# A change to a kernel

A Trainium2 kernel in raw Bass. Each change is traced through the code before it is run; then its result is given, and at the end why.

## The inputs

From the reference program:

~~~python
kernel_name = 'mk_gnn_resnorm_d4_gnn_r32_20a787'
~~~

The reference program's inputs, by name, type and shape:

~~~text
x: float32 [6250, 64]
src: int32 [100000]
dst: int32 [100000]
edge_attr_32: float32 [100000, 32]
edge_type_2: int32 [100000]
L0_gnn_relation_emb: float32 [2, 64]
L0_gnn_att_w: float32 [128, 1]
L0_gnn_att_b: float32 [1]
L0_gnn_W_w: float32 [64, 64]
L0_gnn_W_b: float32 [64]
L1_gnn_W_std: float32 [64, 64]
L1_gnn_a_src_std: float32 [64]
L1_gnn_a_dst_std: float32 [64]
L1_gnn_b_std: float32 [64]
L1_gnn_W_skip: float32 [128, 64]
L1_gnn_a_src_skip: float32 [64]
L1_gnn_a_dst_skip: float32 [64]
L1_gnn_b_skip: float32 [64]
L2_gnn_Wq: float32 [64, 64]
L2_gnn_bq: float32 [64]
L2_gnn_Wk: float32 [64, 64]
L2_gnn_bk: float32 [64]
L2_gnn_Wf: float32 [64, 64]
L2_gnn_bf: float32 [64]
L3_gnn_Wq: float32 [3, 64, 64]
L3_gnn_Wk: float32 [3, 64, 64]
L3_gnn_Wv: float32 [3, 64, 64]
L3_gnn_Wo: float32 [3, 64, 64]
L3_gnn_We: float32 [3, 32, 4]
L3_gnn_Wem: float32 [3, 160, 32]
L3_gnn_bem: float32 [3, 32]
L3_gnn_gn: float32 [3, 64]
L3_gnn_bn: float32 [3, 64]
L3_gnn_ge: float32 [3, 32]
L3_gnn_be: float32 [3, 32]
~~~

## The kernel

This version passes the check below. Parts that the changes do not touch are left out, as marked.

~~~python
from contextlib import ExitStack, contextmanager
import math
import numpy as np
import concourse.bass as bass
from concourse import mybir
F32 = mybir.dt.float32
I32 = mybir.dt.int32
BF16 = mybir.dt.bfloat16
F32R = mybir.dt.float32r
ALU = mybir.AluOpType
ACT = mybir.ActivationFunctionType
AX = mybir.AxisListType
# ... lines 13 to 16 left out
K = 28
CHUNKS = 28
KT = K * CHUNKS
EP = P * KT
LOOPS = CHUNKS // 2
BIG = 1.0e30
REP = 4
# ... lines 24 to 27 left out
class Link:
    def __init__(self, eng, sem, base=0):
        self.eng, self.sem, self.base, self.n = eng, sem, base, 0
    def __call__(self, ins):
        self.n += 1
        ins.then_inc(self.sem, 1)
        self.eng.wait_ge(self.sem, self.base + self.n)
# ... lines 35 to 47 left out
def views(piece, shapes):
    out, at = {}, 0
    for name, shape in shapes.items():
# ... lines 51 to 54 left out
        elif len(shape) == 4:
            ap = ap.rearrange("p (a b c) -> p a b c", b=shape[2], c=shape[3])
        elif len(shape) == 5:
# ... lines 58 to 102 left out
def edge_rows_after(dram, n):
    return dram[n:EP + n, :].rearrange("(p k) w -> p k w", p=P)
def offset(ap):
    return bass.IndirectOffsetOnAxis(ap=ap, axis=0)
# ... lines 107 to 121 left out
def start(nc, g, a):
    with phase(nc) as ph:
# ... lines 124 to 126 left out
        later.update(pairs)
        later["b_rows"] = ph.sbuf("b_rows", [P, 2, K, D])[:]
# ... lines 129 to 131 left out
        g.before, g.after = ph.sbuf("before", [P, P]), ph.sbuf("after", [P, P])
        ph.now = ph.block(drained=False)
        ready = prepare(nc, g, a, ph, banks, work, halves, later["b_rows"])
        layer0_edges(nc, g, a, ph, banks, later, ready)
def prepare(nc, g, a, ph, banks, tiles, halves, b_rows):
# ... lines 137 to 209 left out
    def _(gp):
# ... lines 211 to 216 left out
        for k in range(K):
            gp.indirect_dma_start(b_rows[:, 0, k, :], None, g.d_x[:, :],
# ... lines 219 to 221 left out
    def _(v):
# ... lines 223 to 238 left out
        with v.Fori(0, LOOPS) as t:
            for b in range(2):
                cols = bass.ds((2 * t + b) * K, K)
                v.wait_ge(s["onehot_used"][b], t + 1)
                nc.vector.tensor_tensor(lo_hot[:, b], iota_w[:], mid(lo_b[:, cols], P), ALU.is_equal)
                nc.vector.tensor_tensor(hi_hot[:, b], iota_w[:, 0:C, :], mid(hi_b[:, cols], C),
# ... lines 245 to 280 left out
        table_row(g.src[:, 0:KT], src_i[:], lo_i[:], lo_f[:], hi_f[:])
        link(nc.vector.memset(g.src[:, KT:], 0))
# ... lines 283 to 298 left out
        link(nc.vector.scalar_tensor_tensor(g.key[:], typ_i[:], float(NP), g.src[:, 0:KT], ALU.mult, ALU.add))
# ... lines 300 to 318 left out
    def _(pe):
# ... lines 320 to 323 left out
        with pe.Fori(0, LOOPS) as t:
# ... lines 325 to 347 left out
def layer0_edges(nc, g, a, ph, banks, tiles, ready):
# ... lines 349 to 353 left out
    s = ph.signals("pool_steps spread_link dve_link keys_f keys_turned pairs_ready  sums_copied "
                   "zeros_set b_turned x_spread seed_taken loaded shifted exp_done",
                   "b_loaded spread_done added0 added1 added2 added3 idx_ready pairs_used")
    b_rows, pairs, earlier, sums = (tiles[n] for n in "b_rows pairs earlier sums".split())
    b_f = ph.sbuf("b_f", [P, 2, D, K])
# ... lines 359 to 361 left out
    idx = ph.sbuf("idx", [P, 2, K], I32)
# ... lines 363 to 376 left out
    def _(sp):
# ... lines 378 to 380 left out
        with sp.Fori(0, LOOPS) as t:
            for b in range(2):
                cols = bass.ds((2 * t + b) * K, K)
                sp.wait_ge(s["b_turned"], 2 * t + b + 1)
                sp.dma_start(b_rows[:, 1 - b], edge_rows_after(g.d_b64, K)[:, cols, :]).then_inc(s["b_loaded"][1 - b], 16)
    @block.vector
    def _(v):
# ... lines 388 to 405 left out
        with v.Fori(0, LOOPS) as t:
            for b in range(2):
                chunk = 2 * t + b
                link = Link(v, s["dve_link"], chunk * LINKS)
                cols = bass.ds(chunk * K, K)
                v.wait_ge(s["pairs_used"][b], t + 1)
                nc.vector.tensor_copy(key_f[:, b], g.key[:, cols]).then_inc(s["keys_f"], 1)
# ... lines 413 to 419 left out
                v.wait_ge(s["b_turned"], chunk + 2)
                first = b_f[:, b, :, 0]
                link(nc.vector.scalar_tensor_tensor(first, g.seed[:, 0:D], g.same[:, bass.ds(chunk * K, 1)], first,
                                                    ALU.mult, ALU.add))
                for f0, f1 in SPREAD:
                    part = flat(b_f[:, b, f0:f1, :])
                    last = nc.vector.tensor_tensor_scan(part, ps_same[b][:, 0:MASK_ROWS * K], part, 0.0,
                                                        ALU.mult, ALU.add)
                last.then_inc(s["spread_done"][b], 1)
                v.wait_ge(s["spread_done"][b], t + 1)
                nc.vector.tensor_copy(g.seed[:, 0:D], b_f[:, b, :, K - 1]).then_inc(s["seed_taken"], 1)
# ... lines 431 to 442 left out
                nc.vector.tensor_copy(idx[:, b], idx_f[:]).then_inc(s["idx_ready"][b], 1)
                assert link.n == LINKS, link.n
    @block.tensor
    def _(pe):
        for b in range(2):
            pe.sem_inc(s["pairs_used"][b], 1)
        with pe.Fori(0, LOOPS) as t:
            for b in range(2):
# ... lines 451 to 461 left out
                pe.wait_ge(s["spread_done"][b], t + 1)
                pe.wait_ge(s["sums_copied"], chunk + 1)
                for i, (k0, k1) in enumerate(SG):
                    for k in range(k0, k1):
                        mm = nc.tensor.matmul(ps_sum[:, i, (k - k0) * D:(k - k0 + 1) * D],
                                              pairs[:, b, k, :], b_f[:, b, :, k], start=True, stop=True)
                mm.then_inc(s["pairs_used"][b], 1)
    @block.scalar
    def _(act):
        act.sem_inc(s["sums_copied"], 1)
        act.sem_inc(s["b_turned"], 1)
        def turn_b(chunk, b, loads):
            nc.scalar.copy(mask_rows(ps_same[b])[:, :, 1:], mid(g.same[:, bass.ds(chunk * K + 1, K - 1)], MASK_ROWS))
            act.wait_ge(s["b_loaded"][b], 16 * loads)
            nc.scalar.copy(b_f[:, b], b_rows[:, b].rearrange("p k f -> p f k")).then_inc(s["b_turned"], 1)
# ... lines 477 to 480 left out
        nc.scalar.copy(b_f[:, 0], b_rows[:, 0].rearrange("p k f -> p f k")).then_inc(s["b_turned"], 1)
        with act.Fori(0, LOOPS) as t:
            for b in range(2):
                act.wait_ge(s["pairs_used"][1 - b], t + b + 1)
                act.wait_ge(s["seed_taken"], 2 * t + b + 1)
                turn_b(2 * t + b + 1, 1 - b, t + 1)
# ... lines 487 to 493 left out
    def _(gp):
# ... lines 495 to 504 left out
        with gp.Fori(0, LOOPS) as t:
            for b in range(2):
                chunk = 2 * t + b
                gp.wait_ge(s["idx_ready"][b], t + 1)
                gp.wait_ge(s["sums_copied"], chunk + 2)
                for k in range(K):
# ... lines 511 to 516 left out
                    gp.indirect_dma_start(g.d_acc[r][:, :], offset(idx[:, b, k:k + 1]), sums[:, b, k, :], None,
                                          compute_op=ALU.add).then_inc(added[b][r], 16)
        for r in range(REP):
            for b in range(2):
                gp.wait_ge(added[b][r], 16 * (PER * LOOPS + 1))
# ... lines 522 to 525 left out
COLS = {"gat": 7}
PICKED = max(COLS.values())
AHEAD = 2
STEPS = AHEAD + CHUNKS
# ... lines 530 to 537 left out
def edge_tiles(kind, update=False, clear=None, **_):
    X = COLS.get(kind, 0)
    H = NH if kind == "multi" else 1
    R = D + 2 * H
    TW = {"gat": D + 2, "dot": 2 * D, "multi": 2 * D + DE if update else 2 * D}[kind]
    BW = {"gat": 1, "dot": D, "multi": D + DE if update else D}[kind]
    EW = DE if kind == "multi" else 1
    tiles = dict(b_rows=[P, K, BW], b_f=[P, 2, BW, K], values=[P, 2, R, K], state=[P, K, R],
                 prod=[P, K, D if kind != "gat" else 1], e_rows=[P, 2, K, EW],
                 e_T=[P, K // 4 if kind == "multi" else 1, P], sq=[P, K, EW],
                 zeros=[P, 96])
    tiles.update(mx=[D + H, P + 1], sm=[D + H, P + 1], fac=[D + H, 2, P])
    if kind == "multi":
        tiles.update(em_rows=[P, 1, K, EW], em_out=[P, K, EW])
    if X:
        tiles.update(found=[P, max(EARLY, X - EARLY), TW, SET])
    return dict(rows=[P, 2, K, TW]), tiles
class Picks:
    def __init__(self, nc, ph, kind, ahead):
        X = self.X = COLS[kind]
        self.ahead, self.first = ahead, AHEAD - ahead
        self.s = ph.signals("hot_link hot_made keys_loaded cols_done cols_taken pair_link pairs_made", prefix="pick_")
# ... lines 560 to 562 left out
def step_keys(g, X, step):
    return g.d_key[bass.ds((step - 1) * X * P, X * P)].partition_broadcast(P)
def load_first_keys(nc, g, sp, pk):
    sp.dma_start(pk.keys[:], step_keys(g, pk.X, pk.first + 1)).then_inc(pk.s["keys_loaded"], 16)
def one_hots(nc, g, act, pk, n, place, first=False):
    if not first:
        act.wait_ge(pk.s["cols_done"], pk.X * (n - 2))
    act.wait_ge(pk.s["keys_loaded"], 16 * n)
# ... lines 571 to 575 left out
    X = pk.X
# ... lines 577 to 592 left out
def edges(nc, g, ph, banks, rows, tiles, ready, kind, pk=None, a=None, update=False, clear=None, ahead=0):
    H = NH if kind == "multi" else 1
    FZ = D + H
    R = FZ + H
    table = {"gat": g.d_t66, "dot": g.d_t128, "multi": g.d_t160 if update else g.d_t128}[kind]
    TW = table.shape[1]
    v0 = TW - D if kind != "gat" else 0
    k0 = TW - 2 * D
    spread = {"gat": g.d_b1, "dot": g.d_b64, "multi": g.d_b96 if update else g.d_b64}[kind]
    BW = spread.shape[1]
    seed0 = D + 1 if kind == "gat" else 0
# ... lines 604 to 608 left out
    wide_rows = kind != "gat"
    MR = SPREAD_ROWS if wide_rows else 1
    PARTS = 1
# ... lines 612 to 620 left out
    X = COLS.get(kind, 0)
    KG = K - X
    s = ph.signals("pool_steps sp_steps we_read state_init dve_link logits_done exps_done loaded e_turned e_copied "
                   "we_product we_ready em_copied norm_filled pre_ready gelu_done centred squared var_ready rooted tail_saved "
                   "b_loaded b_turned spread_done mask_ready q_first q_done carried em_first em_spread factors_wide states_done states_turned zeros_set "
                   "states_half tails_wide tails_turned join_link tails_shifted tails_exp tails_joined tails_given stored "
                   "first_link",
                   "idx_ready e_loaded gathered rows_used e_ready e_stored em_loaded em_stored", "edge_")
    rows = rows["rows"]
    b_rows, b_f, values, state, prod, e_rows, e_T, sq, zeros = (
        tiles[n] for n in "b_rows b_f values state prod e_rows e_T sq zeros".split())
    idx = ph.sbuf("idx", [P, 2, K], I32)
    given = ph.sbuf("given", [P, FZ])
    carry = ph.sbuf("carry", [P, D]) if kind != "gat" else None
    maxima = ph.sbuf("maxima", [P, H, K + 1])
    logits = ph.sbuf("logits", [P, H, K])
    factors = ph.sbuf("factors", [P, 2, H, K])
    first_f = ph.sbuf("first_f", [P, H])
    stat = ph.sbuf("stat", [P, 2, K])
    if multi:
        w_cat = ph.sbuf("w_cat", [P, 16 + P])
        we_rows = ph.sbuf("we_rows", [P, K, NH])
        gs = ph.sbuf("gs", [P, 2, DE])
    prime = ph.sbuf("prime", [1, 5])
    wide = ph.sbuf("tail_maxima", [P, FZ])
    mx, sm, fac = (tiles[n] for n in "mx sm fac".split())
    if X:
        picks, keys, hot, member, found = pk.s, pk.keys[:], pk.hot, pk.member, tiles["found"]
        AH, AT = pk.ahead, pk.first
        ps_cols = [banks[:, i % RING, 0:SET * TW] for i in range(X)]
    ps_eT, ps_em, ps_both, ps_same, ps_w, ps_keep = (
        banks[:, 0], banks[:, 1:3], banks[:, 1:4], banks[:, 5, 256:], banks[:, 5], banks[:, 6:8])
    ps_q = banks[:, 4, 0:HEAD_ROWS * K]
    q_rows = ps_q.rearrange("p (f k) -> p f k", k=K)
    same_w = ps_same[:, 0:MR * K].rearrange("p (f k) -> p f k", k=K)
    weights = ps_w[:, 0:H * K].rearrange("p (h k) -> p h k", k=K)
    keep_z = ps_w[:, H * K:2 * H * K].rearrange("p (h k) -> p h k", k=K)
    keep = flat(ps_keep)[:, 0:(H * FR if multi else FR) * K].rearrange("p (f k) -> p f k", k=K)
    ps_t, ps_b = banks[:, 3, 0:2 * P], banks[:, 3, 2 * P:2 * P + 2 * FZ]
    THIRDS = [(i, q, min(q + 3, G4)) for i, q in enumerate(range(0, G4, 3))]
    def product(i, q0, q1):
        return ps_both[:, i, 0:(q1 - q0) * (16 + P)].rearrange("p (q x) -> p q x", x=16 + P)
    em_rows, em_out = (tiles[n] for n in ("em_rows", "em_out")) if multi else (None, None)
    norm = ps_em.rearrange("p a x -> p (a x)")[:, 0:K * DE].rearrange("p (k f) -> p k f", f=DE)
    def e_columns(b, q):
# ... lines 666 to 677 stand in the diff
            sp.dma_start(w_cat[:], a["w_cat"]).then_inc(s["loaded"], 16)
            if not update:
                sp.dma_start(g.d_em[EP:EP + K, :], g.d_edge[0:K, :]).then_inc(s["em_stored"][1], 16)
            if update:
                sp.dma_start(gs[:], a["e_norm"].partition_broadcast(P)).then_inc(s["loaded"], 16)
        for n in range(2, AH + 4 if X else 2):
            sp.wait_ge(picks["hot_made"], n - 1)
            sp.dma_start(keys, step_keys(g, X, n + AT)).then_inc(picks["keys_loaded"], 16)
        if clear is not None:
            sp.wait_ge(s["zeros_set"], 1)
        sp.wait_ge(ready["spread_done"], 16 * C)
        if update:
            sp.dma_start(em_rows[:, 0], edge_rows(g.d_em)[:, 0:K, :]).then_inc(s["em_loaded"][0], 16)
        for c in range(2):
            if c:
                sp.wait_ge(s["b_turned"], c)
            sp.dma_start(b_rows[:], edge_rows(spread)[:, c * K:c * K + K, :]).then_inc(s["b_loaded"], 16)
        def one(t, b, more):
            chunk = 2 * t + b
            cols = bass.ds(chunk * K, K)
            if multi:
                if update:
# ... lines 700 to 708 stand in the diff
            if X and more:
                sp.sem_inc(s["sp_steps"], 1)
                sp.wait_ge(picks["hot_made"], chunk + AH + 3)
                sp.dma_start(keys, step_keys(g, X, chunk + AH + 4 + AT)).then_inc(picks["keys_loaded"], 16)
            if clear is not None:
                sp.dma_start(edge_rows(clear)[:, cols, :], mid(zeros[:], K)).then_inc(s["e_stored"][b], 16)
            if kind == "dot":
# ... lines 716 to 725 stand in the diff
    @block.gpsimd
    def _(gp):
        def gather(t, b, columns):
            gp.wait_ge(s["rows_used"][b], t + 1)
            gp.wait_ge(s["idx_ready"][b], t + 1)
            gp.sem_inc(s["pool_steps"], 1)
            for k in range(columns):
                gp.indirect_dma_start(rows[:, b, k, :], None, table[:, :],
                                      offset(idx[:, b, k:k + 1])).then_inc(s["gathered"][b], 16)
        if X:
            gather(0, 0, KG - X * AH)
            gather(0, 1, KG)
        with gp.Fori(1 if X else 0, LOOPS) as t:
            for b in range(2):
                gather(t, b, KG)
        gp.wait_ge(ready["spread_done"], 16 * C)
        gp.wait_ge(ready["seeded"], 16)
        gp.wait_ge(s["gathered"][0], 16 * (KG * LOOPS - (X * AH if X else 0)))
        gp.wait_ge(s["gathered"][1], 16 * KG * LOOPS)
    @block.scalar
    def _(act):
        def turn_e(n):
            for half, (q0, q1) in enumerate(HALVES):
                act.wait_ge(s["e_turned"], 2 * n + half + 1)
                nc.scalar.copy(flat(e_T[:, q0:q1, :]), ps_eT[:, 0:(q1 - q0) * P]).then_inc(s["e_copied"], 1)
        def widen_mask(start):
            nc.scalar.copy(same_w[:, :, 1:], mid(g.same[:, bass.ds(start + 1, K - 1)], MR)).then_inc(s["mask_ready"], 1)
        def copy_logits(chunk):
            act.wait_ge(s["we_product"], chunk + 1)
            for i, q0, q1 in THIRDS:
                cp = nc.scalar.copy(we_rows[:, 4 * q0:4 * q1, :].rearrange("p (q k) h -> p q (k h)", k=4),
                                    product(i, q0, q1)[:, :, 0:16])
            cp.then_inc(s["we_ready"], 1)
        def save_product(chunk, cols):
            act.wait_ge(s["em_stored"][0], 16 * (chunk + 1))
            for i, q0, q1 in THIRDS:
                cp = nc.scalar.copy(em_out[:, 4 * q0:4 * q1, :].rearrange("p (q k) f -> p q k f", k=4),
                                    product(i, q0, q1)[:, :, 16:].rearrange("p q (k f) -> p q k f", k=4))
            cp.then_inc(s["em_copied"], 1)
            act.wait_ge(s["em_copied"], chunk + 2)
            act.dma_start(edge_rows(g.d_em)[:, cols, :], em_out[:]).then_inc(s["em_stored"][0], 16)
        def turn_b(chunk, b):
            act.wait_ge(s["b_loaded"], 16 * (chunk + 1))
            nc.scalar.copy(b_f[:, b], b_rows[:].rearrange("p k f -> p f k")).then_inc(s["b_turned"], 1)
        act.dma_start(prime[0:1, 0:1], g.d_x[0:1, 0:1]).then_inc(s["stored"], 16)
        for n in range(2, AH + 3 if X else 2):
            one_hots(nc, g, act, pk, n, n % 2, n == 2)
            one_hots_end(nc, act, pk, n, n % 2)
        for b in range(2):
            if update:
                act.dma_start(prime[0:1, 2 + b:3 + b], g.d_x[0:1, 0:1]).then_inc(s["e_stored"][b], 16)
        if multi:
            act.dma_start(prime[0:1, 4:5], g.d_x[0:1, 0:1]).then_inc(s["em_stored"][0], 16)
        act.wait_ge(s["state_init"], 1)
        widen_mask(0)
        for b in range(2):
            turn_b(b, b)
# ... lines 783 to 789 stand in the diff
                turn_e(chunk)
            if update:
                act.wait_ge(s["pre_ready"], chunk + 1)
                nc.scalar.activation(norm, norm, ACT.Gelu_apprx_tanh).then_inc(s["gelu_done"], 1)
                act.wait_ge(s["centred"], chunk + 1)
                nc.scalar.activation(sq[:], norm, ACT.Square).then_inc(s["squared"], 1)
                act.wait_ge(s["var_ready"], chunk + 1)
                nc.scalar.activation(stat[:, 1], stat[:, 1], ACT.Sqrt).then_inc(s["rooted"], 1)
# ... lines 798 to 804 stand in the diff
                copy_logits(chunk)
            if X and more:
                one_hots(nc, g, act, pk, chunk + AH + 3, (b + AH + 1) % 2)
            act.wait_ge(s["logits_done"], chunk + 1)
            nc.scalar.activation(weights, factors[:, 1], ACT.Exp)
            if multi:
                nc.scalar.activation(keep_z[:, :, 1:], factors[:, 0, :, 1:], ACT.Exp)
            nc.scalar.activation(first_f[:], factors[:, 0, :, 0], ACT.Exp).then_inc(s["exps_done"], 1)
            for h in range(H):
                wide = nc.scalar.activation(keep[:, h * FR:(h + 1) * FR, 1:], mid(factors[:, 0, h, 1:], FR), ACT.Exp)
            wide.then_inc(s["factors_wide"], 1)
            if multi:
# ... lines 817 to 829 stand in the diff
            act.wait_ge(s["states_done"], chunk + 1)
            nc.scalar.copy(state[:, :, FA:], values[:, b, FA:, :].rearrange("p f k -> p k f")).then_inc(s["states_turned"], 1)
            act.wait_ge(s["states_turned"], chunk + 3)
            act.dma_start(edge_rows(states)[:, cols, :], state[:]).then_inc(s["stored"], 16)
        pairs(act, one)
        act.wait_ge(s["tails_shifted"], 1)
        nc.scalar.activation(flat(fac[:]), flat(fac[:]), ACT.Exp).then_inc(s["tails_exp"], 1)
        act.wait_ge(s["stored"], 16 * (CHUNKS + 1))
        for b in range(2):
            if update:
                act.wait_ge(s["e_stored"][b], 16 * (LOOPS + 1))
        if multi:
            act.wait_ge(s["em_stored"][0], 16 * (CHUNKS + 1))
    @block.tensor
    def _(pe):
        def columns(n, place, first=False):
            pe.wait_ge(picks["hot_made"], n)
            for i in range(X):
                if i >= RING:
                    pe.wait_ge(picks["cols_taken"], X * (n - 1) + i - RING + 1)
                elif not first:
                    last_user = max(x for x in range(X) if x % RING == i)
                    pe.wait_ge(picks["cols_taken"], X * (n - 2) + last_user + 1)
                for j in range(SETS):
                    for part in range(2):
                        mm = nc.tensor.matmul(ps_cols[i], hot[:, place, i, j, :], flat(g.pair[:, part, j]),
                                              start=(j, part) == (0, 0), stop=(j, part) == (SETS - 1, 1))
                mm.then_inc(picks["cols_done"], 1)
        if X:
            pe.wait_ge(picks["pairs_made"], SETS)
            columns(1, 1, True)
            for n in range(2, AH + 3):
                columns(n, n % 2)
            with pe.Fori(0, LOOPS - 1) as t:
                for b in range(2):
                    columns(2 * t + b + AH + 3, (b + AH + 1) % 2)
        def join_tails():
            pe.wait_ge(s["tails_wide"], 1)
            if multi:
                pe.wait_ge(s["em_copied"], CHUNKS + 1)
            nc.tensor.transpose(ps_t[0:FZ, 0:P], g.tail[:, 0:FZ], g.ident[:])
            nc.tensor.transpose(ps_t[0:FZ, P:2 * P], wide[:], g.ident[:]).then_inc(s["tails_turned"], 1)
            pe.wait_ge(s["tails_joined"], 1)
            nc.tensor.transpose(ps_b[:, 0:FZ], sm[:, 0:P], g.ident[0:FZ, 0:FZ])
            nc.tensor.transpose(ps_b[:, FZ:2 * FZ], mx[:, 0:P], g.ident[0:FZ, 0:FZ]).then_inc(s["tails_given"], 1)
# ... lines 875 to 877 left out
        pe.wait_ge(s["loaded"], 16 * (2 if update else 1))
        def turn(n, b):
            for half, (q0, q1) in enumerate(HALVES):
# ... lines 881 to 885 left out
                mm.then_inc(s["e_turned"], 1)
        def sums(chunk, b, round_):
            pe.wait_ge(s["em_copied"], chunk + 1)
            pe.wait_ge(s["em_spread"], chunk + 1)
            for i, (q0, q1) in enumerate(HALVES):
                nc.tensor.matmul(ps_em[:, i, 0:(q1 - q0) * P], g.ident[:],
                                 b_f[:, b, D:D + DE, 4 * q0:4 * q1].rearrange("p f k -> p k f"), start=True, stop=False)
            pe.wait_ge(s["em_loaded"][0], 16 * (chunk + 1))
# ... lines 894 to 902 left out
        with pe.Fori(0, LOOPS) as t:
            for b in range(2):
                chunk = 2 * t + b
                if update:
# ... lines 907 to 920 left out
    LINKS = {"gat": 6, "dot": 12, "multi": 17 if update else 11}[kind] + (3 if X else 0)
    @block.vector
    def _(v):
        def take(n, buf, at, i0, i1, link):
# ... lines 925 to 927 left out
            for i in range(i0, i1):
                v.wait_ge(picks["cols_done"], X * (n - 1) + i + 1)
                nc.vector.tensor_tensor(found[:, i - i0], ps_cols[i].rearrange("p (w c) -> p w c", c=SET),
                                        mid(member[:, i], TW), ALU.mult).then_inc(picks["cols_taken"], 1)
            v.wait_ge(picks["cols_taken"], X * (n - 1) + i1)
            link(nc.vector.tensor_reduce(rows[:, buf, at + i0:at + i1, :], found[:, 0:i1 - i0], AX.X, ALU.add))
        for b in range(2):
            nc.vector.tensor_copy(idx[:, b], g.src[:, b * K:b * K + K]).then_inc(s["idx_ready"][b], 1)
        for b in range(2):
            v.sem_inc(s["rows_used"][b], 1)
        if not X:
            v.wait_ge(ready["spread_done"], 16 * C)
# ... lines 940 to 953 left out
        if update:
            v.wait_ge(s["loaded"], 32)
        def spread_value(chunk, b, start, before):
            v.wait_ge(s["b_turned"], chunk + 1)
            first = b_f[:, b, :, 0]
            nc.vector.scalar_tensor_tensor(first, before, g.same[:, bass.ds(start, 1)], first,
                                           ALU.mult, ALU.add).then_inc(s["spread_done"], 1)
            v.wait_ge(s["spread_done"], 2 * chunk + 1)
            v.wait_ge(s["mask_ready"], chunk + 1)
            part = flat(b_f[:, b])
            nc.vector.tensor_tensor_scan(part, ps_same[:, 0:K], part, 0.0, ALU.mult, ALU.add).then_inc(s["spread_done"], 1)
        def first_q(chunk, b):
            v.wait_ge(s["b_turned"], chunk + 1)
            v.wait_ge(s["carried"], chunk + 1)
            first = b_f[:, b, 0:D, 0]
            nc.vector.scalar_tensor_tensor(first, carry[:], g.same[:, bass.ds(chunk * K, 1)], first,
# ... lines 970 to 972 left out
        def spread_q(b, i):
            for f0 in range(0, HEAD_ROWS, MR):
                last = nc.vector.tensor_tensor_scan(ps_q[:, f0 * K:(f0 + MR) * K], ps_same[:, 0:MR * K],
                                                    flat(b_f[:, b, i * HEAD_ROWS + f0:i * HEAD_ROWS + f0 + MR, :]),
                                                    0.0, ALU.mult, ALU.add)
            return last
        def product_q(G, i):
            f0, f1 = i * HEAD_ROWS, (i + 1) * HEAD_ROWS
            nc.vector.tensor_tensor(prod[:, :, f0:f1], G[:, :, k0 + f0:k0 + f1],
                                    q_rows.rearrange("p f k -> p k f"), ALU.mult)
            return nc.vector.tensor_copy(carry[:, f0:f1], q_rows[:, :, K - 1])
        def first_em(chunk, b, before):
            v.wait_ge(s["b_turned"], chunk + 1)
            first = b_f[:, b, D:, 0]
            nc.vector.scalar_tensor_tensor(first, before, g.same[:, bass.ds(chunk * K, 1)], first,
                                           ALU.mult, ALU.add).then_inc(s["em_first"], 1)
        def spread_em(chunk, b):
            v.wait_ge(s["em_first"], chunk + 1)
            v.wait_ge(s["mask_ready"], chunk + 1)
            for f0 in range(D, BW, MR):
                part = flat(b_f[:, b, f0:f0 + MR, :])
                last = nc.vector.tensor_tensor_scan(part, ps_same[:, 0:MR * K], part, 0.0, ALU.mult, ALU.add)
            last.then_inc(s["em_spread"], 1)
        if X:
            link = Link(v, s["first_link"])
            for n in range(1, AH + 1):
                at = KG - X * (AH + 1 - n)
                take(n, 0, at, 0, EARLY, link)
                take(n, 0, at, EARLY, X, link)
            take(AH + 1, 0, KG, 0, EARLY, link)
            v.wait_ge(ready["spread_done"], 16 * C)
            v.wait_ge(ready["seeded"], 16)
        if wide_rows:
            nc.vector.tensor_copy(carry[:], g.seed[:, 0:D]).then_inc(s["carried"], 1)
        else:
            spread_value(0, 0, 0, g.seed[:, seed0:seed0 + BW])
        if update:
            first_em(0, 0, g.seed[:, D:BW])
            spread_em(0, 0)
        if X:
            take(AH + 1, 0, KG, EARLY, X, link)
        def one(t, b, more):
            chunk = 2 * t + b
            link = Link(v, s["dve_link"], chunk * LINKS)
            G, B, V = rows[:, b], b_f[:, b].rearrange("p f k -> p k f"), values[:, b]
            cut_c = g.cut[:, bass.ds(chunk * K, K)]
# ... lines 1019 to 1031 stand in the diff
                link(spread_q(b, 1))
                v.wait_ge(s["gelu_done"], chunk + 1)
                v.wait_ge(s["e_loaded"][b], 16 * (t + 1))
                link(nc.vector.tensor_tensor(norm, norm, e, ALU.add))
                link(nc.vector.tensor_reduce(stat[:, 0], norm, AX.X, ALU.add))
                nc.vector.scalar_tensor_tensor(norm, bc(stat[:, 0], DE), -1.0 / DE, norm,
                                               ALU.mult, ALU.add).then_inc(s["centred"], 1)
                link(product_q(G, 1))
                v.wait_ge(s["squared"], chunk + 1)
                link(nc.vector.tensor_reduce(stat[:, 1], sq[:], AX.X, ALU.add))
                nc.vector.tensor_scalar(stat[:, 1], stat[:, 1], 1.0 / DE, 1e-5, ALU.mult, ALU.add).then_inc(s["var_ready"], 1)
                v.wait_ge(s["centred"], chunk + 1)
                link(nc.vector.tensor_tensor(norm, norm, mid(gs[:, 0], K), ALU.mult))
                v.wait_ge(s["rooted"], chunk + 1)
                link(nc.vector.reciprocal(stat[:, 1], stat[:, 1]))
                link(nc.vector.tensor_tensor(norm, norm, bc(stat[:, 1], DE), ALU.mult))
# ... lines 1048 to 1054 stand in the diff
                    if i:
                        spread = spread_q(b, i)
                        if i == NH - 1:
                            spread.then_inc(s["q_done"], 1)
                            v.wait_ge(s["q_done"], chunk + 1)
                        else:
                            link(spread)
                    copied = product_q(G, i)
                    if i < NH - 1:
                        link(copied)
                copied.then_inc(s["carried"], 1)
                v.wait_ge(s["carried"], chunk + 2)
                link(nc.vector.tensor_reduce(logits[:].rearrange("p h k -> p k h"),
                                             prod[:].rearrange("p k (h d) -> p k h d", h=H), AX.X, ALU.add))
                if kind == "dot":
                    link(nc.vector.scalar_tensor_tensor(logits[:, 0], logits[:, 0], 0.2, logits[:, 0],
                                                        ALU.mult, ALU.max))
            if multi:
                v.wait_ge(s["we_ready"], chunk + 1)
                nc.vector.scalar_tensor_tensor(logits[:], logits[:], 0.25, we_rows[:].rearrange("p k h -> p h k"),
                                               ALU.mult, ALU.add).then_inc(s["we_read"], 1)
                v.wait_ge(s["we_read"], chunk + 2)
            for h in range(H):
                last = nc.vector.tensor_tensor_scan(maxima[:, h, 1:], cut_c, logits[:, h], maxima[:, h, 0:1],
                                                    ALU.add, ALU.max)
            link(last)
            nc.vector.tensor_tensor(factors[:, 1], logits[:], maxima[:, :, 1:], ALU.subtract)
            link(nc.vector.tensor_tensor(factors[:, 0], maxima[:, :, 0:K], mid(cut_c, H), ALU.add))
            nc.vector.tensor_tensor(factors[:, 0], factors[:, 0], maxima[:, :, 1:], ALU.subtract).then_inc(s["logits_done"], 1)
            v.wait_ge(s["logits_done"], chunk + 1)
            v.wait_ge(s["states_turned"], chunk + 1)
            nc.vector.tensor_copy(V[:, FZ:R, :], maxima[:, :, 1:])
            nc.vector.tensor_copy(maxima[:, :, 0:1], maxima[:, :, K:K + 1])
            v.wait_ge(s["exps_done"], chunk + 1)
            nc.vector.tensor_copy(V[:, D:FZ, :], weights)
            nc.vector.tensor_tensor(V[:, 0:D, :].rearrange("p (h d) k -> p h d k", h=H),
                                    G[:, :, v0:v0 + D].rearrange("p k (h d) -> p h d k", h=H),
                                    weights.unsqueeze(2).to_broadcast([P, H, HF, K]),
# ... lines 1093 to 1099 stand in the diff
                                    before[:, 0:D].rearrange("p (h d) -> p h d", h=H),
                                    bc(first_f[:], HF), ALU.mult)
            link(nc.vector.tensor_tensor(given[:, D:FZ], before[:, D:FZ], first_f[:], ALU.mult))
            v.wait_ge(s["rows_used"][b], t + 2)
            link(nc.vector.tensor_tensor(V[:, 0:FZ, 0], V[:, 0:FZ, 0], given[:], ALU.add))
            v.wait_ge(s["factors_wide"], chunk + 1)
            if multi:
                nc.vector.tensor_tensor_scan(flat(V[:, D:FZ, :]), flat(keep_z), flat(V[:, D:FZ, :]), 0.0,
                                             ALU.mult, ALU.add)
            for f0, f1, m in SCANS:
                last = nc.vector.tensor_tensor_scan(flat(V[:, f0:f1, :]), flat(keep[:, m:m + f1 - f0, :]),
                                                    flat(V[:, f0:f1, :]), 0.0, ALU.mult, ALU.add)
                if f1 == FA:
                    last.then_inc(s["states_half"], 1)
            last.then_inc(s["states_done"], 1)
            v.wait_ge(s["states_done"], chunk + 1)
            if X and (more or b == 0):
                take(chunk + AH + 2, 1 - b, KG, EARLY, X, link)
            assert link.n == LINKS or not more, (kind, update, link.n)
        pairs(v, one)
        nc.vector.memset(mx[:, 0:1], -BIG)
        nc.vector.memset(sm[:, 0:1], 0.0)
        nc.vector.tensor_copy(g.tail[:, 0:R], values[:, 1, :, K - 1])
        widen_maxima(nc, wide, values[:, 1, FZ:R, K - 1], D, H).then_inc(s["tails_wide"], 1)
        link = Link(v, s["join_link"])
        v.wait_ge(s["tails_wide"], 1)
        v.wait_ge(s["tails_turned"], 1)
        link(nc.vector.tensor_tensor_scan(mx[:, 1:], g.pass_cut[0:FZ, :], ps_t[0:FZ, P:2 * P], mx[:, 0:1],
                                          ALU.add, ALU.max))
        nc.vector.tensor_tensor(fac[:, 1], ps_t[0:FZ, P:2 * P], mx[:, 1:], ALU.subtract)
        link(nc.vector.tensor_tensor(fac[:, 0], mx[:, 0:P], g.pass_cut[0:FZ, :], ALU.add))
        nc.vector.tensor_tensor(fac[:, 0], fac[:, 0], mx[:, 1:], ALU.subtract).then_inc(s["tails_shifted"], 1)
        v.wait_ge(s["tails_exp"], 1)
        link(nc.vector.tensor_tensor(fac[:, 1], fac[:, 1], ps_t[0:FZ, 0:P], ALU.mult))
        nc.vector.tensor_tensor_scan(sm[:, 1:], fac[:, 0], fac[:, 1], sm[:, 0:1], ALU.mult, ALU.add).then_inc(s["tails_joined"], 1)
        v.wait_ge(s["tails_given"], 1)
        link(nc.vector.tensor_copy(g.given[:, 0:2 * FZ], ps_b))
PART_BUFS = 2
TURNS = ((0, 4), (4, GC))
assert C == NG * GC and GC <= 8
def node_tiles(kind, width=D, extra=False, w_o=None, out_w=0, out=None, **_):
    R = D + 2 * (NH if kind == "multi" else 1)
    summing = kind == "sum"
    tiles = dict(agg=[P, C, D], part=[P, PART_BUFS if summing else 1, 2, REP, GC * D if summing else 1],
# ... lines 1144 to 1149 left out
def nodes(nc, g, ph, banks, turned, tiles, kind, rows=None, bias=None, gelu=False, renew=False, w_o=None, h_norm=None, copy=None,
          store=None,
          width=D, weights=None, from_sbuf=False, extra=False, out_w=0, out=None, tables=(),
          spread=None, seed=None, pk=None):
    H = NH if kind == "multi" else 1
    FZ = D + H
    R = FZ + H
    states = g.d_e72 if kind == "multi" else g.d_e66
    gat, multi, summing = kind == "gat", kind == "multi", kind == "sum"
    norm = renew or not gat
# ... lines 1160 to 1162 left out
    PARTS, BUFS = 2 * REP, PART_BUFS
# ... lines 1164 to 1178 left out
    s = ph.signals("dve_link scanned tails_exp boundary written loaded ones_set shifted "
                   "exp_done summed gelu_done mixed activated var_ready rooted normed turned turn_copied stored "
                   "multiplied result_copied tabled spread_done seeded "
# ... lines 1182 to 1201 left out
    fresh = rows[:, :, width - D:width] if gat and not renew else agg
    block = ph.now
    @block.sync
    def _(sp):
        for src, dst in ((w_o, w_o_sb), (None if from_sbuf else weights, w_sb)):
            if src is not None:
                sp.dma_start(dst[:], src).then_inc(s["loaded"], 16)
        for src, dst in ((h_norm, gs), (bias, bias_sb)):
            if src is not None:
                sp.dma_start(dst[:], src.partition_broadcast(P)).then_inc(s["loaded"], 16)
# ... lines 1212 to 1245 left out
    def _(v):
# ... lines 1247 to 1265 left out
        def finish(j):
            cols = slice(*groups[j])
            v.wait_ge(s[f"collected{j}"], 16 * (PARTS if summing else GC))
            if summing:
# ... lines 1270 to 1272 left out
                for ty in range(2):
                    by_node = sums[:, ty, 0].rearrange("p (c f) -> p c f", f=D)
                    last = nc.vector.tensor_tensor(by_node, by_node, bc(g.attention[:, ty, cols], D), ALU.mult)
                link(last)
                nc.vector.tensor_tensor(agg[:, cols, :].rearrange("p c f -> p (c f)"), sums[:, 0, 0],
                                        sums[:, 1, 0], ALU.add).then_inc(s["summed"], 1)
                return
            if not gat:
                if j:
                    v.wait_ge(s["summed"], j)
                link(nc.vector.tensor_scalar(rec[:], st[:, cols, D:D + H], 1e-9, None, ALU.add))
                link(nc.vector.reciprocal(rec[:], rec[:]))
                for h in range(H):
                    w = D // H
                    last = nc.vector.tensor_tensor(agg[:, cols, h * w:(h + 1) * w],
                                                   st[:, cols, h * w:(h + 1) * w], bc(rec[:, :, h], w), ALU.mult)
                last.then_inc(s["summed"], 1)
                return
            h, m, z = g.proj, st[:, cols, 65], st[:, cols, 64]
            link(nc.vector.tensor_tensor(ls[:, 0], h[:, cols, 64], h[:, cols, 65], ALU.add))
# ... lines 1293 to 1301 left out
            nc.vector.tensor_tensor(own[:], h[:, cols, 0:D], bc(share[:, 1], D), ALU.mult)
            link(nc.vector.tensor_tensor(tmp, st[:, cols, 0:D], bc(share[:, 0], D), ALU.mult))
            link(nc.vector.tensor_tensor(own[:], own[:], tmp, ALU.add))
            nc.vector.tensor_tensor(fresh[:, cols, :], own[:], mid(bias_sb[:], GC), ALU.add).then_inc(s["summed"], 1)
        def normalise(j, n=0):
            cols = slice(*groups[j])
            target = (g.h if multi and n == 0 else g.x)[:, cols, :]
            if n:
                v.wait_ge(s["normed"], norms * j + n)
                add = g.h[:, cols, :]
            elif summing:
                v.wait_ge(s["activated"], j + 1)
                add = agg[:, cols, :]
            elif multi:
                v.wait_ge(s["mixed"], j + 1)
                add = ps_mix[:, 0:GC * D].rearrange("p (c f) -> p c f", f=D)
            else:
                v.wait_ge(s["summed"], j + 1)
                add = fresh[:, cols, :]
# ... lines 1321 to 1334 left out
            if copy is not None:
                v.wait_ge(s["normed"], j + 1)
                link(nc.vector.tensor_copy(copy[:, cols, :], target))
# ... lines 1338 to 1357 left out
    def _(act):
# ... lines 1359 to 1366 left out
        def functions(j):
            cols = slice(*groups[j])
            if gat:
                act.wait_ge(s["shifted"], j + 1)
                nc.scalar.activation(flat(share[:]), flat(share[:]), ACT.Exp).then_inc(s["exp_done"], 1)
            if gelu:
                act.wait_ge(s["summed"], j + 1)
                nc.scalar.activation(fresh[:, cols, :], fresh[:, cols, :], ACT.Gelu).then_inc(s["gelu_done"], 1)
# ... lines 1375 to 1409 left out
    def _(pe):
# ... lines 1411 to 1414 left out
        for p, (step, j) in enumerate(order):
            src, src_T, w = turned_rows(step, j)
            ready = "summed" if step == "mix" else "normed" if norm else "gelu_done"
            pe.wait_ge(s[ready], j + 1)
            for i, (k0, k1) in enumerate(TURNS):
                if p:
                    pe.wait_ge(s["turn_copied"], 2 * p - 1 + i)
                for k in range(k0, k1):
                    mm = nc.tensor.transpose(ps_turn[i][0:w, (k - k0) * P:(k - k0 + 1) * P],
                                             src[:, j * GC + k, :], g.ident[:])
                mm.then_inc(s["turned"], 1)
            pe.wait_ge(s["turn_copied"], 2 * p + 2)
            if step == "mix":
                if j and summing:
                    pe.wait_ge(s["activated"], j)
                elif j:
# ... lines 1431 to 1445 left out
    def _(gp):
# ... lines 1447 to 1458 left out
        if out_w:
            d, f0, f1 = spread
            for j, (c0, c1) in enumerate(groups):
                gp.wait_ge(s["result_copied"], NB * (j + 1))
                for c in range(c0, c1):
                    gp.indirect_dma_start(d[:, :], offset(g.idx_first[:, c:c + 1]),
                                          out[:, c, f0:f1], None).then_inc(s["spread_done"], 16)
# ... lines 1466 to 1472 left out
        wide, chunk = ph.shared("wide", *[f for _, f in (node_tiles(**node), edge_tiles(**edge) if edge else ({}, {}))])
# ... lines 1474 to 1481 left out
def build(nc, a, out):
    g = Graph()
    with ExitStack() as ctx:
# ... lines 1485 to 1494 left out
        g.src = sb("src", [P, KT + 2 * K], I32)
# ... lines 1496 to 1515 left out
        with scratch(nc, "proj", [P, C, D + 2]) as proj, scratch(nc, "pair", [P, 2, SETS, D + 2, SET], F32R) as pair:
            g.proj, g.pair = proj, pair
            gat = dict(out=proj, out_w=D + 2, from_sbuf=True, tables=[(g.d_t66, 0, D + 2)],
                       spread=(g.d_b1, D + 1, D + 2), seed=(g.d_t66, D + 2))
            std = dict(gat, weights=g.gat_w[0:D, 1, :])
            layer(nc, g, dict(kind="sum", rows=g.x, w_o=a["l0_w"], **std), dict(kind="gat", ahead=0))
            with nc.Fori(0, 3):
                layer(nc, g, dict(kind="gat", rows=g.h, bias=a["b_std"], gelu=True, **std), dict(kind="gat", ahead=2))
            layer(nc, g, dict(kind="gat", rows=g.xh, bias=a["b_std"], gelu=True, width=2 * D,
                              **dict(gat, weights=g.gat_w[:, 0, :])), dict(kind="gat", clear=g.d_b96, ahead=2))
            layer(nc, g, dict(kind="gat", rows=g.x, bias=a["b_skip"], renew=True, weights=a["l2_w"], extra=True,
                              out_w=3 * D, tables=[(g.d_t128, 0, 2 * D), (g.d_q64, 2 * D, 3 * D)],
                              spread=(g.d_b64, 2 * D, 3 * D), seed=(g.d_q64, D)), dict(kind="dot", a=a))
        layer(nc, g, dict(kind="dot", rows=g.x, copy=g.h, weights=a["l3_w0"], extra=True, out_w=192,
                          tables=[(g.d_t128, 0, 128), (g.d_q64, 128, 192)], spread=(g.d_b64, 128, 192),
                          seed=(g.d_q64, D)), dict(kind="multi", a=w_edges(0)))
        with nc.Fori(0, 2) as i:
            layer(nc, g, dict(kind="multi", rows=g.h, w_o=a["w_o"][i], h_norm=a["h_norm"][i], weights=a["l3_w"][i + 1],
                              extra=True, out_w=256, tables=[(g.d_t160, 0, 160), (g.d_q96, 160, 256)],
                              spread=(g.d_b96, 160, 256), seed=(g.d_q96, 96)),
                  dict(kind="multi", a=w_edges(i + 1), update=True))
        layer(nc, g, dict(kind="multi", w_o=a["w_o"][2], h_norm=a["h_norm"][2], store=out))
_OUT = ((N, D), "float32")
def lay_out(x, src, dst, edge_attr_32, edge_type_2, L0_gnn_relation_emb, L0_gnn_att_w, L0_gnn_att_b, L0_gnn_W_w,
# ... lines 1540 to 1571 left out
    return {
        "x_pad": padded(x, (NP, D)),
        "dst_ext": np.stack([ids[p * KT:p * KT + KT + 2] for p in range(P)]),
        "src_pad": padded(src, (EP,), NP - 1).reshape(P, KT),
# ... lines 1576 to 1599 left out
~~~

## The check

Each version is built for the chip and then run in the instruction-level simulator with its race detector on. The run must end, and the outputs must be finite and agree with the reference within bounds. A version can fail by a data race, a semaphore race, a deadlock, NaN or inf, wrong values, a read of memory that it has not written, or a refusal by the build. The simulator fills memory that was never written with NaN and refuses most reads of bytes that still belong to an earlier tile. The race detector takes semaphore waits and drains, with what follows from them, as order. Queue order serves between TensorE's matmuls and transposes, except in the row-tile case below; on another engine it does not order a compute instruction's write after an earlier compute instruction's read, whatever the distance. It also counts as data races, when nothing orders them, two engines on one PSUM bank and 32-partition quadrant, reads included; two matmuls from different row tiles of one tiling mode into one bank and quadrant; and two Pool instructions in which different Q7 cores both read or both write the same 16 partitions, the cores being counted from each operand's start partition. A wait on an engine's compute instruction covers its earlier compute instructions. Most reads of SBUF or PSUM bytes last written under another tensor's name are refused, padding included.

## Change 1, to the kernel above

~~~diff
--- before.py
+++ after.py
@@ -666,12 +666,11 @@
         return e_rows[:, b, 4 * q:4 * q + 4, :].rearrange("p k f -> p (k f)")
     block = ph.now
     def pairs(eng, body):
-        with eng.Fori(0, LOOPS - 1 if X else LOOPS) as t:
+        with eng.Fori(0, LOOPS - 1) as t:
             for b in range(2):
                 body(t, b, True)
-        if X:
-            for b in range(2):
-                body(LOOPS - 1, b, False)
+        for b in range(2):
+            body(LOOPS - 1, b, False)
     @block.sync
     def _(sp):
         if multi:
@@ -700,9 +699,10 @@
                     sp.wait_ge(s["e_stored"][b], 16 * (t + 1))
                 sp.sem_inc(s["sp_steps"], 1)
                 sp.dma_start(e_rows[:, b], edge_rows(g.d_edge)[:, cols, :]).then_inc(s["e_loaded"][b], 16)
-            sp.wait_ge(s["b_turned"], chunk + 2)
-            sp.dma_start(b_rows[:], edge_rows_after(spread, 2 * K)[:, cols, :]).then_inc(s["b_loaded"], 16)
-            if update:
+            if more:
+                sp.wait_ge(s["b_turned"], chunk + 2)
+                sp.dma_start(b_rows[:], edge_rows_after(spread, 2 * K)[:, cols, :]).then_inc(s["b_loaded"], 16)
+            if update and (more or b == 0):
                 sp.sem_inc(s["sp_steps"], 1)
                 sp.wait_ge(s["norm_filled"], chunk + 1)
                 sp.dma_start(em_rows[:, 0], edge_rows_after(g.d_em, K)[:, cols, :]).then_inc(s["em_loaded"][0], 16)
@@ -716,10 +716,12 @@
                 sp.dma_start(edge_rows(g.d_edge)[:, cols, :],
                              edge_rows(a["edge_pad"])[:, cols, :]).then_inc(s["e_stored"][b], 16)
         pairs(sp, one)
+        if kind == "gat":
+            sp.wait_ge(picks["keys_loaded"], 16 * (AH + CHUNKS + 1))
         if multi and not update:
             sp.wait_ge(s["em_stored"][1], 16)
         if update:
-            sp.wait_ge(s["em_loaded"][0], 16 * (CHUNKS + 1))
+            sp.wait_ge(s["em_loaded"][0], 16 * CHUNKS)
         if kind == "dot" or clear is not None:
             for b in range(2):
                 sp.wait_ge(s["e_stored"][b], 16 * LOOPS)
@@ -783,7 +785,7 @@
         def one(t, b, more):
             chunk = 2 * t + b
             cols = bass.ds(chunk * K, K)
-            if not wide_rows:
+            if not wide_rows and (more or b == 0):
                 act.wait_ge(s["spread_done"], (PARTS + 1) * (chunk + 1))
                 widen_mask((chunk + 1) * K)
             if multi and not update:
@@ -798,7 +800,7 @@
                 turn_e(chunk)
                 act.wait_ge(s["e_ready"][b], t + 1)
                 act.dma_start(edge_rows(g.d_edge)[:, cols, :], e_rows[:, b]).then_inc(s["e_stored"][b], 16)
-            if wide_rows:
+            if wide_rows and (more or b == 0):
                 act.wait_ge(s["q_done"], chunk + 1)
                 widen_mask((chunk + 1) * K)
             if multi:
@@ -817,13 +819,14 @@
                 save_product(chunk, cols)
             if X and more:
                 one_hots_end(nc, act, pk, chunk + AH + 3, (b + AH + 1) % 2)
-            if wide_rows:
-                act.wait_ge(s["q_done"], chunk + 1)
-            else:
-                act.wait_ge(s["spread_done"], (PARTS + 1) * (chunk + 1) + 1)
-            if update:
-                act.wait_ge(s["em_first"], chunk + 2)
-            turn_b(chunk + 2, b)
+            if more:
+                if wide_rows:
+                    act.wait_ge(s["q_done"], chunk + 1)
+                else:
+                    act.wait_ge(s["spread_done"], (PARTS + 1) * (chunk + 1) + 1)
+                if update:
+                    act.wait_ge(s["em_first"], chunk + 2)
+                turn_b(chunk + 2, b)
             act.wait_ge(s["stored"], 16 * (chunk + 1))
             act.wait_ge(s["states_half"], chunk + 1)
             nc.scalar.copy(state[:, :, 0:FA], values[:, b, 0:FA, :].rearrange("p f k -> p k f"))
@@ -1019,13 +1022,14 @@
             if wide_rows:
                 first_q(chunk, b)
                 link(spread_q(b, 0))
-                if update:
+                if update and (more or b == 0):
                     v.wait_ge(s["em_spread"], chunk + 1)
                     first_em(chunk + 1, 1 - b, b_f[:, b, D:, K - 1])
             else:
                 v.wait_ge(s["spread_done"], 2 * (chunk + 1))
             v.wait_ge(s["gathered"][b], 16 * (KG * (t + 1) - (X * AH if X and b == 0 else 0)))
-            nc.vector.tensor_copy(idx[:, b], g.src[:, bass.ds((chunk + 2) * K, K)]).then_inc(s["idx_ready"][b], 1)
+            if more:
+                nc.vector.tensor_copy(idx[:, b], g.src[:, bass.ds((chunk + 2) * K, K)]).then_inc(s["idx_ready"][b], 1)
             if update:
                 e = e_rows[:, b]
                 link(product_q(G, 0))
@@ -1048,7 +1052,8 @@
                 nc.vector.tensor_tensor(e, norm, mid(gs[:, 1], K), ALU.add).then_inc(s["e_ready"][b], 1)
             if kind == "gat":
                 link(nc.vector.tensor_tensor(logits[:, 0], G[:, :, D], B[:, :, 0], ALU.add))
-                spread_value(chunk + 1, 1 - b, (chunk + 1) * K, b_f[:, b, :, K - 1])
+                if more or b == 0:
+                    spread_value(chunk + 1, 1 - b, (chunk + 1) * K, b_f[:, b, :, K - 1])
                 link(nc.vector.scalar_tensor_tensor(logits[:, 0], logits[:, 0], 0.2, logits[:, 0], ALU.mult, ALU.max))
             else:
                 for i in range(0 if not update else 2, NH):
@@ -1093,7 +1098,7 @@
                                     ALU.mult).then_inc(s["rows_used"][b], 1)
             if X and (more or b == 0):
                 take(chunk + AH + 2, 1 - b, KG, 0, EARLY, link)
-            if update:
+            if update and (more or b == 0):
                 spread_em(chunk + 1, 1 - b)
             before = values[:, 1 - b, 0:FZ, K - 1]
             nc.vector.tensor_tensor(given[:, 0:D].rearrange("p (h d) -> p h d", h=H),
~~~

### Trace

1. The hunks, in order.
 - `pairs`: every kind now runs `Fori(0, LOOPS - 1)`, then two Python-level bodies with `more=False`. LOOPS = 14, so chunks 0..25 are looped and 26, 27 are peeled.
 - SP `one`: the `b_rows` load runs only under `more`. The `em_rows` load runs under `more or b == 0`.
 - SP tail: a gat wait on `keys_loaded`. The `em_loaded` target falls from CHUNKS+1 to CHUNKS.
 - ACT: both `widen_mask` sites (bank 5, `mask_ready`) skip chunk 27.
 - ACT: `turn_b` with its waits (`b_f`, `b_turned`) skips 26 and 27.
 - DVE: `first_em`, `spread_value` and `spread_em` skip 27. The `idx` copy skips 26 and 27.

2. `b_loaded` / `b_turned`. SP loads 2 ahead of the body and 26 inside it, giving 28 × 16. ACT's `turn_b(b, b)` does 2, and `turn_b(chunk + 2, b)` does 26, up to argument 27.
 - First trip: SP chunk 0 waits `b_turned` ≥ 2, which the two prologue turns meet.
 - Middle trip: chunk 12 waits 14, met by `turn_b(13)` of chunk 11.
 - Last trip: chunk 25 waits 27, met by `turn_b(26)` of chunk 24.
 - ACT's last `turn_b(27)` waits `b_loaded` ≥ 448 = 16 × 28, exactly the total.
 - The readers are `first_q(27)`, `spread_value(27)` and `first_em(27)`, each needing `b_turned` ≥ 28. That closes with none left over.

3. Mask, gat. `widen_mask(0)` and 27 more give `mask_ready` 28. Does any reader want 29? `spread_value(chunk, ...)` waits chunk+1, and its largest argument is 27, issued in chunk 26, so 28. `spread_done` gets 2 from the prologue and 2 × 27, so 56. DVE chunk 27 waits `2 * (chunk + 1)` = 56, exactly met. ACT's widen in chunk 26 waits 54, met by chunk 25's `spread_value(26)`. Its `turn_b` wait in chunk 25 is 2 × 26 + 1 = 53, also met. No cycle here.

4. Mask, wide kinds. In update, `spread_em(27)` waits `mask_ready` 28, written by ACT chunk 26 after `q_done` ≥ 27. DVE raises `q_done` in chunk 26 before it reaches `spread_em(27)`, so it is satisfied. For dot and plain multi, `first_q`'s remaining lines are left out. Its printed waits are chunk+1, and it is called with at most 27.

5. `em_first` / `em_spread` / `em_loaded`, update only.
 - `em_first`: 1 + 27 = 28. `spread_em(27)` waits 28, and ACT's `turn_b(27)` in chunk 25 waits `chunk + 2` = 27, made at DVE chunk 25 by `first_em(26)`.
 - `em_spread`: 28. DVE's `wait_ge(s["em_spread"], chunk + 1)` in chunk 26 needs 27. PE `sums(27)` needs 28.
 - `em_loaded`: 1 + 27 = 28 × 16. PE's `16 * (chunk + 1)` at 27 is 448, and the new SP tail `16 * CHUNKS` is 448.
 - Could PE call `sums` one chunk further ahead? The call lines (907 to 920) are left out. The printed loop runs `Fori(0, LOOPS)`, and `sums` reads `b_f[:, b, ...]` under chunk+1 waits, so nothing printed asks for chunk 28.

6. `idx_ready`. Each buffer gets 1 + 13 = 14. `gather` waits t+1, with t at most 13, so 14. With X, `gather(0, ...)` stands outside and the loop starts at 1, with the same last value. `gathered` totals are untouched, and Pool's own end waits stay equal to them.

7. The `keys_loaded` wait, gat. Is 16 × (AH + 29) reachable? `load_first_keys` gives 1, `range(2, AH + 4)` gives AH+2, and chunks 0..25 give 26, since that line was already under `X and more`. The sum is AH + 29, that is 31 for AH = 2 and 29 for AH = 0. The call site of `load_first_keys` is left out, but `one_hots` waits `16 * n` for load n, which fixes the counting. The last load's gate is `hot_made` ≥ 25 + AH + 3 = AH + 28, and ACT's last one-hot is numbered AH + 28. Exactly reachable. This wait matters because the last keys load has no consumer and no later `b_rows` load follows it.

8. Other DMA ends. The final `b_rows` load is waited by ACT's `turn_b(27)`, the final `em_rows` load by the SP tail, `e_stored` and `stored` by their old tail waits. The Trainium skill's DMA page says a DMA is complete only at its full semaphore increment; each of these waits for the full total.

9. `LINKS`. `Link(v, s["dve_link"], chunk * LINKS)` needs chunk 26 to make exactly LINKS links, although the assertion lets `not more` through. Which removed DVE calls use `link`? `spread_value`, `first_em`, `spread_em` and the `idx` copy all use other signals. The two `take` calls run at chunk 26 because b == 0. Chunk 26 therefore keeps LINKS, and chunk 27 starts from a correct base. Only gat chunk 27 is short, with nothing after it.

10. Removed ordering in chunk 27. `ps_same` and `weights` both lie in bank 5, and the Trainium skill's PSUM page makes two engines on one bank and quadrant a collision. ACT no longer waits `q_done` or `spread_done` there. Its next bank-5 write is `activation(weights, ...)`, after `logits_done` ≥ 28. DVE raises that after all its scans over `ps_same`, including `spread_em(27)` from chunk 26. In the other direction, DVE reads `weights` only after `exps_done`, raised after `keep_z`. Dropping the `mask_ready` wait loses nothing, since the matching ACT write is gone too.

11. `b_f` and `idx` reuse. PE reads `b_f` for chunks 26 and 27 with no later `turn_b` to overwrite it. Pool's reads of `idx` for those chunks have no later copy. Both hazards shrink. Data: chunk 27's B was spread in chunk 26 from chunk 26's last column for gat, and via `first_q(27)` and `carry` for wide kinds. The skipped work concerned chunks 28 and 29 only. The end uses `values[:, 1, :, K - 1]`, that is chunk 27.

12. Peeled bodies with integer t = 13: `bass.ds(chunk * K, K)` takes plain integers, as gat's peeled bodies already did. The uses of `AH` are guarded by `X`. No operand, tile or bank grows, so space is unchanged.

13. Weighing. Each count lands on its last reader exactly. The riskiest new access is ACT's bank-5 `weights` write in chunk 27 without its former `q_done` wait; `act.wait_ge(s["logits_done"], chunk + 1)` closes it. The remaining doubt sits in the left-out PE lines. The forecast is a pass.

Verdict before the run: it passes the check (chance of passing: 88 in 100).

### Result

The version failed with a data race.

~~~text
RaceCondition: Single-core race (core 0)
WRITE(wide_10636) without proper synchronization with prior op READ(wide_10636) which is PE instruction #18024, but this WRITE is only synchronized with PE instructions through #18023. The current op is SDMA packets on HWDGE queue of SP (qSPDynamicHW) engines 0,1,2,3,4,5,6,7,8,9,10,11,12,13,14,15 (#601 on engine 0).
Prior Instruction I-11969 :  PE Matmult wait:S[edge_e_loaded1]>=R[PE_tmp_11937] out=[dt.float32@banks_10637_set:[[4096, 128], [1, 128]]] in=[dt.float32@ident_set:[[128, 128], [1, 128]], dt.float32@wide_10636_set+14112:[[19202, 128], [1, 128]]] start_tensor_calc=True stop_tensor_calc=True is_transpose=True tile_size=(128, 128) tile_position=(0, 0) 
Current Instruction I-11523 :  SP DMACopy out=[dt.float32@wide_10636_set+14112:[[19202, 128], [1, 896]]] in=[dt.float32@d_edge_set+24192:[[25088, 128], [1, 896]]] queue=qSPDynamicHW mode=Copy oob_is_err=True cce_op=AluOpType.bypass single_packet=False ant_dge_precooked=True  update:S[edge_e_loaded1]+=16
~~~

## Trying a fix

SP's `e_rows[:, b]` load is a write with no order after a PE transpose that reads the same bytes. The source offset 24192 is 27 × 896, so the load is chunk 27's, buffer 1; the last transposes there are chunk 25's. In update, `e_stored` orders the load; in plain multi nothing before it does, except the previous body's `b_turned` wait. Before the change, SP chunk 26 waited for 28, raised by `turn_b(27)` in ACT chunk 25, after `turn_e(25)` had waited for both `e_turned` halves. Putting that wait under `if more:` leaves SP only 27, from ACT chunk 24. The repair must order chunk 27's load after the transposes that `turn_e(25)` waits for. Waiting in chunk 26 does so and avoids a negative `e_turned` target at chunk 0. Chunk 26's load keeps its order through chunk 25's wait; no other printed load has this slip.

~~~diff
--- before.py
+++ after.py
@@ -700,6 +700,7 @@
                 sp.sem_inc(s["sp_steps"], 1)
                 sp.dma_start(e_rows[:, b], edge_rows(g.d_edge)[:, cols, :]).then_inc(s["e_loaded"][b], 16)
+            if more or b == 0:
+                sp.wait_ge(s["b_turned"], chunk + 2)
             if more:
-                sp.wait_ge(s["b_turned"], chunk + 2)
                 sp.dma_start(b_rows[:], edge_rows_after(spread, 2 * K)[:, cols, :]).then_inc(s["b_loaded"], 16)
             if update and (more or b == 0):
~~~

Chunk 26 again waits for `b_turned` 28, which the prologue's 2 turns and the body's 26 reach exactly. ACT's `turn_b(27)` needs only the `b_rows` load of SP chunk 25, so the wait closes no cycle. Chunk 27 still has no unreachable wait for 29, and the useless loads stay removed. No space or other count changes. The remaining risk is a second order lost by the peeled ACT or DVE work, hidden so far, perhaps against left-out PE lines. Chance of passing: 88 in 100.

The patched version passed the check.

The pass confirms that the lost `b_turned` wait was the fault. The patch cures it but orders more than needed: every kind waits again in chunk 26, and SP also awaits ACT's `turn_b(27)`, not just the transposes. "needs only the `b_rows` load" is false: ACT first waits for `q_done` (in gat for `spread_done`) and, in `multi`, for `e_turned`. Calling the read chunk 25's rests on left-out PE calls. The patched version was not run on a chip.

## Why change 1 failed

The rule, from the message and the check, is that a DMA's write into a reused buffer needs a wait that follows the earlier read on another engine. Before the change, the wait for `b_rows` supplied it to `e_rows` as well, because ACT's `turn_e(chunk)` comes before `turn_b(chunk + 2, b)`. On a chip, the Trainium skill's DMA page lets only a semaphore wait before issue hold a DMA back, so the transpose may read chunk 27's rows (not run).

The trace in hindsight. Step 2's counts hold, but it looked at too little. It followed the moved `sp.wait_ge(s["b_turned"], chunk + 2)` only as a gate for the `b_rows` load under it, and closed on the counts. It assumed that a wait removed together with its load protects nothing else.

No step visited `sp.dma_start(e_rows[:, b], ...)`, the unchanged line just above. Asking, kind by kind, what orders that load after the transposes of two chunks earlier would have shown a wait of its own only under `if update:`. Running SP's chunks 25, 26 and 27 for plain `multi` would then have shown no wait on PE or ACT after the one for 27. The patched version puts one back in chunk 26.

Step 10 examined waits removed on ACT and DVE for bank 5, but not SP's. Step 11 treated `b_f` and `idx` reuse and left out `e_rows`. Step 13's "Each count lands on its last reader exactly" speaks of the counts and not of the order they lent to other buffers. Step 13 also named the wrong places: the riskiest new access was not ACT's `weights` write but SP's `e_rows` load in chunk 27, and the missing wait could be seen in the printed SP lines.

To carry over. When a wait is dropped together with the operation it gated, as in a peeled last iteration, check every later operation on that queue for one that was ordered after another engine's accesses only through that wait, separately for each kernel variant.
